# A change to a kernel

A Trainium2 kernel in raw Bass. Each change is traced through the code before it is run; then its result is given, and at the end why.

## The inputs

The reference program's inputs, by name, type and shape:

~~~text
L0_attn_Z_in: float32 [4, 256, 256]
L0_attn_A_l: float32 [32, 32]
L0_attn_r_l: float32 [1]
L0_attn_B_l: float32 [32, 32]
L0_attn_C_l: float32 [32, 32]
L0_ffn_rn_pre1: float32 [256]
L0_ffn_rn_pre2: float32 [256]
L0_ffn_rn_post1: float32 [256]
L0_ffn_rn_post2: float32 [256]
L0_ffn_rn_post: float32 [256]
L0_ffn_w_gate: float32 [256, 1024]
L0_ffn_w_up: float32 [256, 1024]
L0_ffn_w_down: float32 [1024, 256]
L0_ffn_router_w: float32 [256, 8]
L0_ffn_router_scale: float32 [256]
L0_ffn_per_expert_scale: float32 [8]
L0_ffn_we_gate: float32 [8, 256, 128]
L0_ffn_we_up: float32 [8, 256, 128]
L0_ffn_we_down: float32 [8, 128, 256]
L1_attn_w_dkv: float32 [128, 256]
L1_attn_w_q: float32 [256, 256]
L1_attn_w_uk: float32 [256, 128]
L1_attn_w_uv: float32 [256, 128]
L1_attn_w_o: float32 [256, 256]
L1_ffn_wg: float32 [256, 8]
L1_ffn_w1: float32 [8, 128, 256]
L1_ffn_w2: float32 [8, 256, 128]
~~~

## The kernel

This version passes the check below. Parts that the changes do not touch are left out, as marked.

~~~python
from collections import namedtuple
from contextlib import ExitStack
import concourse.bass as bass
from concourse import mybir
F32 = mybir.dt.float32
F32R = mybir.dt.float32r
U32 = mybir.dt.uint32
ALU = mybir.AluOpType
ACT = mybir.ActivationFunctionType
AX = mybir.AxisListType
P = 128
D = 256
TOKENS = 1024
TILES = TOKENS // P
BT = 4
BLK = BT * P
KC = D // P
E = 8
J0 = 8
U0 = J0 + E
U1 = E
LN_EPS = 1e-5
RMS_EPS = 1e-6
ROOT = float(D) ** -0.5
SA = 32
HEADS = 16
HD = D // HEADS
SLOT = 32
SEQ = 256
LAG = 2
STAGES = ["ffn0", "attn0", "ffn0", "ffn1", "attn1", "ffn1"]
NORMS = [(0, 0), (0, 1), (1, 0), (2, 0), (1, 1), (2, 1), (3, 0), (3, 1), (4, 0), (4, 1), (5, 0), (5, 1)]
HOSTED = (1, 2)
BY_ACT = 7
WA = 2 * D + 2 * P + D + D + 2 * D
W_Q, W_C, W_K, W_V, W_O = 0, 2 * D, 3 * D, 4 * D, 5 * D
PAIRS = HEADS // 2
PAIR = 2 * HD
K_ROWS = 3 * PAIR
ONE_COL = K_ROWS + 4
GROUP = 4
TURN = 6
SUM = 12
OUT_STEPS = (27, 29, 32, 34, 36, 38)
V_STEPS = (27, 44)
LN_STEPS = (57, 61)
Z_STEP = 66
HALF = PAIRS // 2
SLOTS = 8
AHEAD = 6
STACKED = 16 * 9
Stage = namedtuple("Stage", "s kind p gap k before after d0 d1")
FAR = 3.0e38
NA = 3
N_SETUP = 6
def program(nc, x_in, w0, w1, wr, pre, posts, att0, r0, ident_in, cap_in, iota_in, wa, rows_in, zeros_in, bias_in, split_out, out,
            stages=STAGES):
    with ExitStack() as ctx:
        def sb(name, shape, dt=F32):
            return ctx.enter_context(nc.sbuf_tensor(name, shape, dt))
        def sem(name):
            return ctx.enter_context(nc.semaphore(name))
        ps = ctx.enter_context(nc.psum_tensor("ps", [P, 8, 512], F32))
        x = sb("x", [P, TILES, D])
        z2 = sb("z", [P, 2, BT, D])
        zh = sb("zh", [P, KC, BLK], F32R)
        zl = sb("zl", [P, KC, BLK], F32R)
        w1_h = sb("w1_h", [P, E, 2 * D], F32R)
        w1_l = sb("w1_l", [P, E, 2 * D], F32R)
        NST = 2
# ... lines 71 to 121 left out
        with ExitStack() as first:
            def sb0(name, shape, dt=F32R):
                return first.enter_context(nc.sbuf_tensor(name, shape, dt))
# ... lines 125 to 130 left out
        bias = sb("bias", [P, 3 * P])
# ... lines 132 to 136 left out
        qs = sb("qs", [P, SLOTS, SEQ], F32R)
        ks = sb("ks", [P, SLOTS, 2, SEQ], F32R)
# ... lines 139 to 150 left out
        nmin = sb("nmin", [P, 2, 4, 2])
# ... lines 152 to 215 left out
        sel_in_s = sem("attn1_consts_loaded")
# ... lines 217 to 219 left out
        pair_s = sem("k_pair_ready")
        q_pair_s = sem("q_pair_ready")
# ... lines 222 to 234 left out
        kh_s = sem("k_hi")
        kl_s = sem("k_lo")
        v_ps = sem("v_in_psum")
        v_s = sem("v_ready")
        s_ps = sem("scores_in_psum")
        sm_s = sem("scores_biased")
# ... lines 241 to 257 left out
        yt_s = sem("attn1_tile_added")
# ... lines 259 to 273 left out
        def zt_count(p):
            return sum(1 for st in plan for b in range(2) if norm(st, b) <= p)
        def norm(st, b):
            return st.p + b * st.gap
        def last_norm(p):
            return max(i for i in range(p) if NORMS[i][1] == NORMS[p][1])
        def hosted(fb):
            return fb - 1 if fb in HOSTED else None
        def units(st, b, kind):
            return {"ffn0": U0, "ffn1": U1}[kind] * ({"ffn0": st.d0, "ffn1": st.d1}[kind] + b * (st.kind == kind))
        def before(st, b):
            return st.kind if b else st.before
        attn1_p = [st.p for st in plan if st.kind == "attn1"][0]
        blocks_before_attn1 = [st.d1 for st in plan if st.kind == "attn1"][0] if "attn1" in stages else 0
        def prepare_at(st, b):
            return 5 if b == 0 else 4
        last_ffn0 = max(st.s for st in plan if st.kind == "ffn0")
        WL = 4
        TK = 11
        PV_BANK = 5
        MISC_BANK, OUT_BANK = 6, 7
        def q_bank(b, m):
            return (3, 7 if b else 0)[m]
        def c_bank(b):
            return 2
        def k_bank(b, m):
            return ((1, MISC_BANK), (MISC_BANK, 4))[b][m]
        def v_bank(n):
            return MISC_BANK if n >= 2 else 2 + n
        def head(hd):
            return hd // 2 % SLOTS, hd % 2
        def score_bank(hd):
            return hd % 2
        def turned_bank(hd):
            return 3 + hd % 2
        def out_bank(n, t):
            return PV_BANK if t and n == 3 else OUT_BANK
        @block.sync
        def _(sp):
            def load_x(b):
                sp.dma_start(x[:, BT * b:BT * (b + 1), :],
                             x_in[BLK * b:BLK * (b + 1), :].rearrange("(t p) d -> p t d", p=P)).then_inc(x_in_s[b], 16)
            def store(lo, hi):
                sp.dma_start(out[P * lo:P * hi, :].rearrange("(t p) d -> p t d", p=P), x[:, lo:hi, :]).then_inc(out_s, 16)
            def write(b, m, kind):
                hi, lo, hi_s, lo_s = ((qh, ql, qh_s, ql_s), (kh, kl, kh_s, kl_s))[kind]
                sp.wait_ge(hi_s, 2 * b + m + 1)
                sp.wait_ge(lo_s, 2 * b + m + 1)
                for i, src in enumerate((hi, lo)):
                    sp.dma_start(split_out[kind, i, b, P * m:P * (m + 1), :], src[:, m, :].bitcast(F32))\
                      .then_inc(written_s[kind][m], 16)
            def read(h):
                n, m, i = h // 2, h % 2, h % 2
                b, cols, rows = n // 2, slice(n % 2 * SEQ, (n % 2 + 1) * SEQ), slice(P * m, P * (m + 1))
                if h >= 2:
                    sp.wait_ge(pair_s, HALF * (h - 1))
                    sp.wait_ge(q_pair_s, HALF * (h - 1))
                sp.wait_ge(written_s[0][m], 32 * (b + 1))
                for part, hl in enumerate((0, 1, 0)):
                    sp.dma_start(q_raw[PAIR * part:PAIR * (part + 1), i, :, :],
                                 split_out[0, hl, b, rows, cols].rearrange("(a r) q -> r a q", r=PAIR))\
                      .then_inc(stack_s[i], 16)
                sp.wait_ge(written_s[1][m], 32 * (b + 1))
                for part, hl in enumerate((0, 0, 1)):
                    src = split_out[1, hl, b, rows, cols].rearrange("(a e r) q -> e r a q", e=2, r=HD)
                    for e in range(2):
                        r = PAIR * part + HD * e
# ... lines 341 to 349 left out
            if "attn1" in stages:
                for b in range(2):
                    sp.wait_ge(x_s[b], last_ffn0 + 1)
                sp.dma_start(wa_raw, wa).then_inc(wa_s, 16)
                sp.dma_start(bias[:, :], bias_in).then_inc(sel_in_s, 16)
                sp.dma_start(rows_raw, rows_in).then_inc(sel_in_s, 16)
                sp.dma_start(k_raw[0:K_ROWS, :, :, :, :].rearrange("p i a e q -> p (i a e q)"),
                             zeros_in.partition_broadcast(K_ROWS)).then_inc(zero_s, 16)
                sp.wait_ge(zero_s, 16)
                for m, kind in ((0, 0), (0, 1), (1, 1), (1, 0)):
# ... lines 360 to 374 left out
        def _(pool):
# ... lines 376 to 380 left out
            def ln_scale(p):
# ... lines 382 to 389 left out
                if p:
                    pool.wait_ge(zs_s, p)
                nc.gpsimd.tensor_scalar(zs_e[:, :], mv[:, :, 1], mul, add, ALU.mult, ALU.add).then_inc(zse_s, 1)
                pool.wait_ge(zse_s, p + 1)
                if p:
# ... lines 395 to 398 left out
                if p >= BY_ACT:
                    pool.wait_ge(mean_n_s, p - BY_ACT + 1)
                    pool.wait_ge(zs_s, p + 1)
                    nc.gpsimd.tensor_tensor(shift_z[:, :], mean_n[:, :], zs[:, :], ALU.mult).then_inc(shift_z_s, 1)
            def rms(i, squares, ready, fb, mul, add):
                pool.wait_ge(squares, fb + 1)
                nc.gpsimd.tensor_scalar(ssq_e[:, i, :], ssq[:, i, :], mul, add, ALU.mult, ALU.add).then_inc(rms_e_s, 1)
                state["rms"] += 1
                pool.wait_ge(rms_e_s, state["rms"])
                nc.gpsimd.tensor_tensor(rinv[:, i, :], ssq_e[:, i, :], half[:, :], ALU.pow).then_inc(ready, 1)
            def moe_rms(fb):
                rms(1, msq_s, rm_s, fb, 1.0 / D, RMS_EPS)
            def sum_rms(fb):
                rms(2, csq_s, rc_s, fb, 4.0 / D, 4.0 * RMS_EPS)
# ... lines 413 to 434 left out
            def mask(hd):
                pool.wait_ge(exp_s, hd + 1)
                both = pbt[:, hd // 4 % 2, hd % 4, 0:2 * P].rearrange("p (c q) -> p c q", c=2)
                nc.gpsimd.affine_select(both, both, pattern=[[0, 2], [1, P]], compare_op=ALU.is_ge, fill=0.0, base=0,
                                        channel_multiplier=-1).then_inc(cap_s, 1)
            def round_pair(gp):
                h, slot = gp // HALF, gp % SLOTS
                if gp % HALF == 0:
                    pool.wait_ge(stack_s[h % 2], STACKED * (h // 2 + 1))
                if gp >= SLOTS:
                    pool.wait_ge(t_ps, 2 * (gp - SLOTS) + 2)
                nc.gpsimd.tensor_copy(ks[0:K_ROWS, slot, :, :], k_raw[0:K_ROWS, h % 2, gp % HALF, :, :]).then_inc(pair_s, 1)
            ln_scale(0)
            for st in plan:
# ... lines 449 to 479 left out
        def _(pe):
            def split3(o, lh, ll, rh, rl, start, stop, **kw):
                pe.matmul(o, lh, rh, start=start, stop=False, **kw)
                pe.matmul(o, ll, rh, start=False, stop=False, **kw)
                return pe.matmul(o, lh, rl, start=False, stop=stop, **kw)
            def transposes(p):
                pe.wait_ge(z_s, p + 1)
                if p == attn1_p + 1:
                    for done in (qh_s, ql_s):
                        pe.wait_ge(done, 2)
                    for done in (kh_s, kl_s):
                        pe.wait_ge(done, 1)
                if p == 0:
                    pe.wait_ge(ident_s, 16)
# ... lines 494 to 497 left out
                mm.then_inc(zt_s, 1)
            def logits_t(which, bank, first):
                if first:
                    pe.wait_ge(wr_split, 1)
                for kc in range(KC):
                    mm = split3(ps[:, bank, :], wr_h[:, which, kc, :], wr_l[:, which, kc, :],
                                zh[:, kc, :], zl[:, kc, :], kc == 0, kc == KC - 1)
                mm.then_inc(lgt_ps_s, 1)
            def logits(bank, n):
                pe.wait_ge(lgt_s, n + 1)
                for t in range(BT):
                    mm = pe.transpose(ps[:, bank, t * E:(t + 1) * E], lgt[:, t * P:(t + 1) * P], ident[0:E, 0:E])
                mm.then_inc(lg_ps_s, 1)
            def left_downs(st, b):
                if before(st, b) == "ffn0":
                    for i in (LAG, 1):
                        down0(units(st, b, "ffn0") - i)
                if before(st, b) == "ffn1":
                    for i in (LAG, 1):
                        down1(units(st, b, "ffn1") - i)
            def block_start(st, b):
                if before(st, b) == "ffn0":
                    pe.wait_ge(prod_s, units(st, b, "ffn0") - 1)
                if before(st, b) == "ffn1":
                    pe.wait_ge(ah1_s, units(st, b, "ffn1"))
                if before(st, b) != "attn1":
                    transposes(norm(st, b))
                left_downs(st, b)
            def split_ready(p):
                pe.wait_ge(zh_s, zt_count(p))
                pe.wait_ge(zl_s, zt_count(p))
# ... lines 529 to 625 left out
            def down1(n):
                c, slot = n % U1, (U0 * f0 + n) % NA
                pe.wait_ge(al1_s, n + 1)
                if f0 or n >= 2:
                    pe.wait_ge(acc_s, E * f0 + n - 1)
                if "attn1" in stages and n == U1 * 2:
                    pe.wait_ge(yt_s, 8)
                for t in range(BT):
                    mm = split3(ps[:, 6 - 2 * (n % 2) + t // 2, (t % 2) * D:(t % 2 + 1) * D],
                                ah[:, slot, t * P:(t + 1) * P], al[:, slot, t * P:(t + 1) * P],
                                w1_h[:, c, D:], w1_l[:, c, D:], True, True)
                mm.then_inc(down1_s, 1)
            def attn1(st):
                p = st.p
                block_start(st, 0)
                pe.wait_ge(wal_s, WL)
                split_ready(p)
                project_c(0)
                project_q(0, 0)
                project_k(0, 0)
                pe.wait_ge(acc_s, E * f0 + U1 * st.d1 - 1)
                project_k(0, 1)
                project_q(0, 1)
                project_v(0)
                project_v(1)
                transposes(p + 1)
                split_ready(p + 1)
                project_c(1)
                project_q(1, 0)
                project_k(1, 0)
                project_q(1, 1)
                project_k(1, 1)
                for s in range(4 * HEADS + SUM):
                    if s < 4 * HEADS:
                        scores(s)
                    if s % GROUP == 1 and GROUP < s < 4 * HEADS + GROUP:
                        shift_turn(s // GROUP - 1)
                    if TURN <= s < 4 * HEADS + TURN:
                        scores_t(s - TURN)
                    if s % GROUP == 0 and s >= SUM:
                        for c in range(2):
                            pv((s - SUM) // GROUP, c)
                    for n in range(3):
                        if s - HEADS * n in OUT_STEPS:
                            i = OUT_STEPS.index(s - HEADS * n)
                            (out_back, out_turn, out_project)[i % 3](n, i // 3)
                    if s in V_STEPS:
                        project_v(2 + V_STEPS.index(s))
                    if s == Z_STEP and st.after:
                        pe.wait_ge(sm_s, 4 * HEADS)
                        transposes(p + 2)
                if st.after != "ffn1":
                    for step in (out_back, out_turn, out_project):
                        step(3, 0)
                        step(3, 1)
            def project_q(b, m):
                if b and m == 0:
                    pe.wait_ge(v_s, 2)
                for kc in range(KC):
                    w = W_Q + kc * D + m * P
                    mm = split3(ps[:, q_bank(b, m), :], wa_h[:, w:w + P], wa_l[:, w:w + P], zh[:, kc, :], zl[:, kc, :],
                                kc == 0, kc == KC - 1)
                mm.then_inc(q_ps, 1)
            def project_c(b):
                if b:
                    pe.wait_ge(v_s, 1)
                for kc in range(KC):
                    w = W_C + kc * P
                    mm = split3(ps[:, c_bank(b), :], wa_h[:, w:w + P], wa_l[:, w:w + P], zh[:, kc, :], zl[:, kc, :],
                                kc == 0, kc == KC - 1)
                mm.then_inc(c_ps, 1)
            def project_k(b, m):
                pe.wait_ge(ch_s, b + 1)
                pe.wait_ge(cl_s, b + 1)
                if b and m == 0:
                    pe.wait_ge(kh_s, 2)
                    pe.wait_ge(kl_s, 2)
                w = W_K + m * P
                split3(ps[:, k_bank(b, m), :], wa_h[:, w:w + P], wa_l[:, w:w + P], ch[:, :], cl[:, :], True, True)\
                    .then_inc(k_ps, 1)
            def project_v(n):
                if n == 1:
                    pe.wait_ge(qh_s, 1)
                    pe.wait_ge(ql_s, 1)
                elif n == 2:
                    pe.wait_ge(qh_s, 4)
                    pe.wait_ge(ql_s, 4)
                    pe.wait_ge(kh_s, 4)
                    pe.wait_ge(kl_s, 4)
                elif n == 3:
                    pe.wait_ge(v_s, 3)
                for i in range(2):
                    t = 2 * (n % 2) + i
                    mm = split3(ps[:, v_bank(n), i * D:(i + 1) * D], ch[:, t * P:(t + 1) * P],
                                cl[:, t * P:(t + 1) * P], wa_h[:, W_V:W_V + D], wa_l[:, W_V:W_V + D], True, True)
                mm.then_inc(v_ps, 1)
            def scores(hd):
                slot, e = head(hd)
                if e == 0:
                    pe.wait_ge(pair_s, hd // 2 + 1)
                    pe.wait_ge(q_pair_s, hd // 2 + 1)
                if hd >= 2:
                    pe.wait_ge(sm_s, hd - 1)
                pe.matmul(ps[:, score_bank(hd), 0:P], qs[0:K_ROWS, slot, 0:P], ks[0:K_ROWS, slot, e, 0:P],
                          start=True, stop=True)
                pe.matmul(ps[:, score_bank(hd), P:3 * P], qs[0:K_ROWS, slot, P:SEQ],
                          ks[0:K_ROWS, slot, e, :], start=True, stop=True).then_inc(s_ps, 1)
            def shift_turn(g):
                if g == 0:
                    pe.wait_ge(shz_s, 2)
                    pe.wait_ge(ch_s, 2)
                    pe.wait_ge(cl_s, 2)
                    pe.wait_ge(acc_s, E * f0 + U1 * blocks_before_attn1)
                pe.wait_ge(shl_s, g + 1)
                if g:
                    pe.wait_ge(sht_s, g)
                for i in range(4):
                    mm = pe.transpose(ps[:, 2, i * P:(i + 1) * P], shift[:, g % 2, i, :], ident[:, :])
                mm.then_inc(sht_ps, 1)
            def scores_t(hd):
                slot, e = head(hd)
                bank = turned_bank(hd)
                if hd == 0:
                    pe.wait_ge(rows_s, 2)
                    pe.wait_ge(qh_s, 3)
                    pe.wait_ge(ql_s, 3)
                if hd == 1:
                    pe.wait_ge(kh_s, 4)
                    pe.wait_ge(kl_s, 4)
                pe.wait_ge(sht_s, hd // GROUP + 1)
                if hd >= 2:
                    pe.wait_ge(exp_s, hd - 1)
                pe.matmul(ps[:, bank, 0:P], ks[:, slot, e, P:SEQ], qs[:, slot, P:SEQ],
                          start=True, stop=True)
                pe.matmul(ps[:, bank, P:3 * P], ks[:, slot, e, 0:P], qs[:, slot, :],
                          start=True, stop=True).then_inc(t_ps, 1)
            def pv(g, c):
                n, gi = divmod(g, 4)
                if c == 0:
                    pe.wait_ge(cap_s, GROUP * (g + 1))
                    if gi == 0:
                        pe.wait_ge(v_s, n + 1)
                    if g:
                        pe.wait_ge(ot_s, g)
                for j in range(4):
                    o = ps[SLOT * j:SLOT * (j + 1), PV_BANK, g % 2 * SEQ + c * P:(g % 2 + 1) * SEQ]
                    mm = pe.matmul(o, va[:, 2 * (n % 2) + c, 4 * gi + j, :],
                                   pbt[:, g % 2, j, P * (1 - c):P * (3 - 2 * c)], start=c == 0, stop=c == 1,
                                   skip_group_check=True, tile_position=(0, SLOT * j))
                if c == 1:
                    mm.then_inc(pv_ps, 1)
            def out_back(n, t):
                pe.wait_ge(ot_s, 4 * (n + 1))
                if n == 3:
                    pe.wait_ge(yt_s, 2 * n)
                elif 2 * n + t:
                    pe.wait_ge(yt_s, 2 * n + t)
                for g in range(4):
                    mm = pe.transpose(ps[:, out_bank(n, t), g * P:(g + 1) * P], ot[n % 2][:, g, t * P:(t + 1) * P],
                                      ident[:, :])
                mm.then_inc(ob_ps, 1)
            def out_turn(n, t):
                pe.wait_ge(on_s, 2 * n + t + 1)
                for kc in range(KC):
                    mm = pe.transpose(ps[:, out_bank(n, t), kc * P:(kc + 1) * P], on[:, t, kc * P:(kc + 1) * P],
                                      ident[:, :])
                mm.then_inc(o2_ps, 1)
            def out_project(n, t):
                pe.wait_ge(oth_s, 2 * n + t + 1)
                pe.wait_ge(otl_s, 2 * n + t + 1)
                for kc in range(KC):
                    w = W_O + kc * D
                    mm = split3(ps[:, out_bank(n, t), 0:D], oth[n][:, t, kc, :], otl[n][:, t, kc, :],
                                wa_h[:, w:w + D], wa_l[:, w:w + D], kc == 0, kc == KC - 1)
                mm.then_inc(y_ps, 1)
            def attn0_mt(a, i):
                z = z2[:, a, :, :]
                if i == 0:
                    pe.wait_ge(z_s, NORMS.index((1, a)) + 1)
                    pe.wait_ge(a0_set, 3)
                else:
                    pe.wait_ge(mt_s, 2 * a + 1)
                for c in range(2):
                    for t in range(2):
                        mm = pe.matmul(ps[:, 7, c * D + t * P:c * D + (t + 1) * P],
                                       z[:, 2 * i + t, c * P:(c + 1) * P], m0[:, t, :], start=True, stop=True)
                mm.then_inc(mt_ps_s, 1)
            def attn0_px(a):
                pe.wait_ge(tk, TK * routed["ffn0", HOSTED[a]] + 1)
                for i in range(2):
                    mm = pe.matmul(ps[0:SA, 6, i * D:(i + 1) * D], pt[:, :], z2[0:SA, a, 2 * i, :], start=True, stop=True)
                mm.then_inc(px_ps_s, 1)
            def attn0_scores(a, i):
                pe.wait_ge(px_s, a + 1)
                if i:
                    pe.wait_ge(mt_s, 2 * a + 2)
                for c in range(2):
                    mm = pe.matmul(ps[:, 6 + i, c * D:(c + 1) * D], z2[0:SA, a, 2 * i, c * P:(c + 1) * P],
                                   pxs[:, i, :], start=True, stop=True)
                mm.then_inc(sc_ps_s, 1)
            def attn0_out(a, i):
                pe.wait_ge(mt_s, 2 * a + i + 1)
                pe.wait_ge(att_s, 2 * a + i + 1)
                pe.wait_ge(attz_s, 2 * a + i + 1)
                for dt in range(2):
                    for c in range(2):
                        mm = pe.matmul(ps[:, 6 + i, dt * D:(dt + 1) * D], mt[:, i, c, dt * P:(dt + 1) * P],
                                       att[:, i, c, :], start=c == 0, stop=c == 1)
                mm.then_inc(o0_s, 1)
# ... lines 835 to 843 left out
        def _(act):
            def weights_hi(u):
                act.wait_ge(stage_s[u % NST], 16 * (u // NST + 1))
                raw = stage[:, u % NST, :]
                if u < U0:
                    if u == 0:
                        act.wait_ge(pre_s, 16)
                    for kc in range(KC):
                        nc.scalar.activation(w0u_h[:, u, kc, :, :], raw[:, kc * D:(kc + 1) * D], ACT.Copy,
                                             scale=pre_c[:, int(u >= J0), kc:kc + 1])
                    nc.scalar.activation(w0d_h[:, u, :], raw[:, 2 * D:3 * D], ACT.Copy).then_inc(w_hi, 1)
                else:
                    nc.scalar.activation(w1_h[:, u - U0, :], raw[:, 0:2 * D], ACT.Copy).then_inc(w_hi, 1)
            def normalise(p):
                b = NORMS[p][1]
                act.wait_ge(shift_z_s, p - BY_ACT + 1)
                act.wait_ge(zt_s, zt_count(last_norm(p)))
                for t in range(BT):
                    a = nc.scalar.activation(z2[:, b, t, :], x[:, BT * b + t, :], ACT.Identity, bias=shift_z[:, t:t + 1],
                                             scale=zs[:, t:t + 1])
                a.then_inc(z_s, 1)
            def z_hi(p):
                act.wait_ge(zt_s, zt_count(p))
                for kc in range(KC):
                    a = nc.scalar.activation(zh[:, kc, :], ps[:, kc, :], ACT.Copy)
                a.then_inc(zh_s, 1)
            def squares(i, src, wait, before, done):
                act.wait_ge(*wait)
                if before[1]:
                    act.wait_ge(*before)
                for t in range(BT):
                    a = nc.scalar.activation(sq[:, t, :], src(t), ACT.Square, accum_out=ssq[:, i, t:t + 1])
                a.then_inc(done, 1)
            def logits_t_out(n, bank):
                act.wait_ge(lgt_ps_s, n + 1)
                nc.scalar.activation(lgt, ps[0:E, bank, :], ACT.Copy).then_inc(lgt_s, 1)
            def exps(n):
                act.wait_ge(lsh_s, n + 1)
                nc.scalar.activation(lex[:, :, :], lsh[:, :, :], ACT.Exp).then_inc(lex_s, 1)
            def gelu(n):
                act.wait_ge(gu_s, n + 1)
                if n >= 2:
                    act.wait_ge(prod_s, n - 1)
                nc.scalar.activation(gel[:, n % 2, :], ps[:, 2 * (n % 2), :], ACT.Gelu_apprx_tanh).then_inc(gelu_s, 1)
            def act_hi(n):
                act.wait_ge(prod_s, n + 1)
                if n >= NA:
                    act.wait_ge(down_s, n - NA + 1)
                nc.scalar.activation(ah[:, n % NA, :], act32[:, n % 2, :], ACT.Copy).then_inc(ah_s, 1)
            def moe_squares(fb):
                squares(1, lambda t: macc[:, t, :], (acc_s, E * (fb + 1)), (dsq_s, fb + 1), msq_s)
            def sum_squares(fb):
                squares(2, lambda t: comb[:, t, :], (comb_s, fb + 1), (msq_s, fb + 1), csq_s)
            def left_hi(st, b):
                if before(st, b) == "ffn0":
                    act_hi(units(st, b, "ffn0") - 1)
# ... lines 900 to 935 left out
            def ffn1(st):
                p, k = st.p, st.k
                for b in range(2):
                    for c in range(U1):
# ... lines 940 to 970 left out
                        if fb == 1 and c in (4, 5) and "attn1" in stages:
                            act.wait_ge(sel_in_s, 32)
                            slots = slice((c - 4) * SLOTS // 2, (c - 3) * SLOTS // 2)
                            nc.scalar.activation(ks[K_ROWS:P, slots, :, :].rearrange("p s e q -> p s (e q)"),
                                                 rows_raw.rearrange("p (o q) -> p o q", o=1)
                                                 .broadcast_to([P - K_ROWS, SLOTS // 2, 2 * SEQ]), ACT.Copy).then_inc(rows_s, 1)
            def q_hi(b, m):
                act.wait_ge(q_ps, 2 * b + m + 1)
                if b:
                    act.wait_ge(written_s[0][m], 32)
                nc.scalar.activation(qh[:, m, :], ps[:, q_bank(b, m), :], ACT.Copy, scale=-(HD ** -0.5)).then_inc(qh_s, 1)
            def c_hi(b):
                act.wait_ge(c_ps, b + 1)
                nc.scalar.activation(ch[:, :], ps[:, c_bank(b), :], ACT.Copy).then_inc(ch_s, 1)
            def k_hi(b, m):
                act.wait_ge(k_ps, 2 * b + m + 1)
                if b:
                    act.wait_ge(written_s[1][m], 32)
                nc.scalar.activation(kh[:, m, :], ps[:, k_bank(b, m), :], ACT.Copy).then_inc(kh_s, 1)
            def v_out(n):
                act.wait_ge(v_ps, n + 1)
                act.wait_ge(wal_s, WL + 2)
                if n >= 2:
                    act.wait_ge(pv_ps, 4 * (n - 1))
                t = 2 * (n % 2)
                nc.scalar.activation(va[:, t:t + 2, :, 0:HD], ps[:, v_bank(n), :].rearrange("p (t h d) -> p t h d", t=2, d=HD),
                                     ACT.Copy).then_inc(v_s, 1)
            def attn1(st):
                p = st.p
# ... lines 1000 to 1037 left out
                if st.after != "ffn1":
                    out_hi(3, 0)
                    out_hi(3, 1)
            def round_q(gp):
                h, slot = gp // HALF, gp % SLOTS
                if gp % HALF == 0:
                    act.wait_ge(stack_s[h % 2], STACKED * (h // 2 + 1))
                if gp >= SLOTS:
                    act.wait_ge(t_ps, 2 * (gp - SLOTS) + 2)
                nc.scalar.activation(qs[0:K_ROWS, slot, :], q_raw[0:K_ROWS, h % 2, gp % HALF, :], ACT.Copy)\
                  .then_inc(q_pair_s, 1)
            def shift_out(g):
                slot, _ = head(GROUP * g)
                act.wait_ge(sht_ps, g + 1)
                if g >= SLOTS // 2:
                    act.wait_ge(t_ps, GROUP * (g - SLOTS // 2 + 1))
                nc.scalar.activation(qs[K_ROWS:P, slot:slot + 2, :],
                                     ps[K_ROWS:P, 2, :].rearrange("p (a q) -> p a q", a=2), ACT.Copy).then_inc(sht_s, 1)
            def probs(hd):
                act.wait_ge(t_ps, hd + 1)
                if hd >= 8:
                    act.wait_ge(pv_ps, hd // GROUP - 1)
                nc.scalar.activation(pbt[:, hd // GROUP % 2, hd % GROUP, :], ps[:, turned_bank(hd), 0:3 * P], ACT.Exp,
                                     scale=-1.0).then_inc(exp_s, 1)
            def out_t(g):
                act.wait_ge(pv_ps, g + 1)
                if g >= 8:
                    act.wait_ge(ob_ps, 2 * (g // 4 - 1))
                nc.scalar.activation(ot[g // 4 % 2][:, g % 4, :], ps[:, PV_BANK, g % 2 * SEQ:(g % 2 + 1) * SEQ], ACT.Copy).then_inc(ot_s, 1)
            def out_hi(n, t):
                act.wait_ge(o2_ps, 2 * n + t + 1)
                nc.scalar.activation(oth[n][:, t, :, :].rearrange("p c q -> p (c q)"), ps[:, out_bank(n, t), 0:D], ACT.Copy)\
                  .then_inc(oth_s, 1)
            def attn0_mt(a, i):
                act.wait_ge(mt_ps_s, 2 * a + i + 1)
                nc.scalar.activation(mt[:, i, :, :], ps[:, 7, :], ACT.Copy).then_inc(mt_s, 1)
            def attn0_relu(a, i):
                act.wait_ge(sc_ps_s, 2 * a + i + 1)
                nc.scalar.activation(att[:, i, :, :], ps[:, 6 + i, :], ACT.Relu).then_inc(att_s, 1)
# ... lines 1077 to 1089 left out
        def _(dve):
            steps = {"tk": 0}
            step = sem("setup_dve")
            V = nc.vector
# ... lines 1094 to 1107 left out
            def router_weights():
                dve.wait_ge(const_s, 16 * N_SETUP)
                dve.wait_ge(pre_s, 16)
                dve.wait_ge(setup_pool, 3)
                for kc in range(KC):
                    V.tensor_scalar(wr_raw[:, 0, kc, :], wr_raw[:, 0, kc, :], pre_c[:, 2, kc:kc + 1], ROOT,
                                    ALU.mult, ALU.mult).then_inc(step, 1)
                dve.wait_ge(step, KC)
                V.tensor_copy(wr_h[:, :, :, 0:E], wr_raw[:, :, :, :]).then_inc(step, 1)
                dve.wait_ge(step, 1 + KC)
                V.tensor_tensor(wr_l[:, :, :, 0:E], wr_raw[:, :, :, :], wr_h[:, :, :, 0:E].bitcast(F32),
                                ALU.subtract).then_inc(wr_split, 1)
# ... lines 1120 to 1148 left out
            def z_lo(p):
                dve.wait_ge(zh_s, zt_count(p))
                for kc in range(KC):
                    i = V.tensor_tensor(zl[:, kc, :], ps[:, kc, :], zh[:, kc, :].bitcast(F32), ALU.subtract)
                i.then_inc(zl_s, 1)
            def tstep(i):
                i.then_inc(tk, 1)
                steps["tk"] += 1
            def tdone():
                dve.wait_ge(tk, steps["tk"])
            def take_logits(n, bank):
                dve.wait_ge(lg_ps_s, n + 1)
                tstep(V.tensor_copy(lg[:, :, :].rearrange("p t e -> p (t e)"), ps[:, bank, 0:BT * E]))
            def shift_logits(n, top):
# ... lines 1163 to 1180 left out
                tstep(V.tensor_reduce(selm[:, :, :], eq[:, :, :, 0:top], AX.X, ALU.add))
            def expert_weights(n, kind, slot):
                dve.wait_ge(lex_s, n + 1)
                tdone()
# ... lines 1185 to 1196 left out
                else:
                    V.tensor_scalar(gs1[:, :, :], gs[:, :, :], 1.0, None, ALU.add).then_inc(step, 1)
                    steps["f1"] = steps.get("f1", 0) + 1
                    dve.wait_ge(step, 1 + KC + 2 * steps["f1"] - 1)
# ... lines 1201 to 1203 left out
                assert steps["tk"] == TK * (n + 1)
            def accumulate(sums, ready, count, total, e, base, slot, n_tk):
                dve.wait_ge(ready, count)
                if e == 0:
# ... lines 1208 to 1218 left out
            def acc0(n):
                fb, c = divmod(n, U0)
                if c < J0:
                    return
                e = c - J0
                if e == 0 and fb:
                    dve.wait_ge(mn_s, fb)
                accumulate(macc, down_s, n + 1, E * fb + e, e, 6 if e % 2 == 0 else 4, fb % 2,
                           TK * (routed["ffn0", fb] + 1))
            def product(n):
                dve.wait_ge(gelu_s, n + 1)
                if n >= 2:
                    dve.wait_ge(ah_s, n - 1)
                    dve.wait_ge(al_s, n - 1)
                V.tensor_tensor(act32[:, n % 2, :], gel[:, n % 2, :], ps[:, 2 * (n % 2) + 1, :], ALU.mult)\
                 .then_inc(prod_s, 1)
            def act_lo(n):
                dve.wait_ge(ah_s, n + 1)
                if n >= NA:
                    dve.wait_ge(down_s, n - NA + 1)
                V.tensor_tensor(al[:, n % NA, :], act32[:, n % 2, :], ah[:, n % NA, :].bitcast(F32), ALU.subtract)\
                 .then_inc(al_s, 1)
            def dense_norm(fb):
                dve.wait_ge(rd_s, fb + 1)
                if fb:
                    dve.wait_ge(fin_s, fb)
                for t in range(BT):
                    i = V.scalar_tensor_tensor(comb[:, t, :], ps[:, 4 + t // 2, (t % 2) * D:(t % 2 + 1) * D],
                                               rinv[:, 0, t:t + 1], post_b[:, 0:D], ALU.mult, ALU.mult)
                i.then_inc(dn_s, 1)
            def moe_norm(fb):
                dve.wait_ge(rm_s, fb + 1)
                dve.wait_ge(dn_s, fb + 1)
                if fb:
                    dve.wait_ge(x_s[(fb - 1) % 2], x_count(fb - 1))
                for t in range(BT):
                    i = V.scalar_tensor_tensor(tmp[:, t, :], macc[:, t, :], rinv[:, 1, t:t + 1],
                                               post_b[:, D:2 * D], ALU.mult, ALU.mult)
                i.then_inc(mn_s, 1)
                dve.wait_ge(mn_s, fb + 1)
                V.tensor_tensor(comb[:, :, :], comb[:, :, :], tmp[:, :, :], ALU.add).then_inc(comb_s, 1)
            def finish0(fb, b):
                dve.wait_ge(rc_s, fb + 1)
                dve.wait_ge(comb_s, fb + 1)
                for t in range(BT):
                    i = V.scalar_tensor_tensor(tmp[:, t, :], comb[:, t, :], rinv[:, 2, t:t + 1],
                                               post_b[:, 2 * D:3 * D], ALU.mult, ALU.mult)
                i.then_inc(fin_s, 1)
                dve.wait_ge(fin_s, fb + 1)
                xb = x[:, BT * b:BT * (b + 1), :]
                V.tensor_tensor(xb, xb, tmp[:, :, :], ALU.add).then_inc(x_s[b], 1)
            def x_count(fb):
                return [st.s for st in plan if st.kind == "ffn0" and st.k == fb // 2 * 2][0] + 1
            def left_lo(st, b):
                left_acc(st, b, 3)
                if before(st, b) == "ffn0":
                    act_lo(units(st, b, "ffn0") - 1)
            def left_acc(st, b, i):
                if before(st, b) == "ffn0":
                    acc0(units(st, b, "ffn0") - i)
                if before(st, b) == "ffn1":
                    acc1(units(st, b, "ffn1") - i)
            def prepare(p, part):
                if p < norms and not (part and p >= BY_ACT):
                    (normalise if part else ln_stats)(p)
# ... lines 1284 to 1386 left out
            def stage_of(fb):
                return [st.s for st in plan if st.kind == "ffn1" and st.k == fb // 2 * 2][0]
# ... lines 1389 to 1407 left out
            def q_lo(b, m):
                dve.wait_ge(qh_s, 2 * b + m + 1)
                if b:
                    dve.wait_ge(written_s[0][m], 32)
                V.scalar_tensor_tensor(ql[:, m, :], ps[:, q_bank(b, m), :], -(HD ** -0.5), qh[:, m, :].bitcast(F32),
                                       ALU.mult, ALU.subtract).then_inc(ql_s, 1)
            def c_lo(b):
                dve.wait_ge(ch_s, b + 1)
                V.tensor_tensor(cl[:, :], ps[:, c_bank(b), :], ch[:, :].bitcast(F32), ALU.subtract).then_inc(cl_s, 1)
            def k_lo(b, m):
                dve.wait_ge(kh_s, 2 * b + m + 1)
                if b:
                    dve.wait_ge(written_s[1][m], 32)
                V.tensor_tensor(kl[:, m, :], ps[:, k_bank(b, m), :], kh[:, m, :].bitcast(F32), ALU.subtract)\
                 .then_inc(kl_s, 1)
            def attn1(st):
                p = st.p
# ... lines 1425 to 1439 left out
                k_lo(1, 1)
                for s in range(4 * HEADS + SUM):
                    if s < 4 * HEADS:
                        bias_min(s)
                    if s % GROUP == GROUP - 1 and s < 4 * HEADS:
                        shift_hi(s // GROUP)
                        shift_lo(s // GROUP)
                    for n in range(3):
                        for t in range(2):
                            if s - HEADS * n == OUT_STEPS[3 * t] + 1:
                                out_norm(n, t)
                            if s - HEADS * n == OUT_STEPS[3 * t + 1] + 2:
                                out_lo(n, t)
                            if s - HEADS * n == OUT_STEPS[3 * t + 2] + 1:
                                out_add(p, n, t)
                    if s in LN_STEPS:
                        prepare(p + 2, LN_STEPS.index(s))
                if st.after != "ffn1":
                    for t in range(2):
                        out_norm(3, t)
                    for t in range(2):
                        out_lo(3, t)
                    for t in range(2):
                        out_add(p, 3, t)
            def bias_min(hd):
                dve.wait_ge(s_ps, hd + 1)
                if hd == 0:
                    dve.wait_ge(sel_in_s, 32)
                for c, (lo, hi) in enumerate(((0, P), (P, 3 * P))):
                    s = ps[:, score_bank(hd), lo:hi]
                    i = V.tensor_tensor_reduce(s, s, bias[:, lo:hi], 1.0, FAR, ALU.add, ALU.min,
                                               nmin[:, hd // GROUP % 2, hd % GROUP // 2 * 2 + c, hd % 2:hd % 2 + 1])
                i.then_inc(sm_s, 1)
            def shifts(g):
                cols = shift[:, g % 2, :, :]
                return nmin[:, g % 2, :, :], cols[:, :, K_ROWS:K_ROWS + 2], cols[:, :, K_ROWS + 2:K_ROWS + 4]
            def shift_hi(g):
                m, hi, lo = shifts(g)
                dve.wait_ge(sm_s, GROUP * (g + 1))
                if g == 0:
                    dve.wait_ge(shz_s, 2)
                if g >= 2:
                    dve.wait_ge(sht_ps, g - 1)
                V.tensor_copy(hi.bitcast(F32R), m).then_inc(shh_s, 1)
            def shift_lo(g):
                m, hi, lo = shifts(g)
                dve.wait_ge(shh_s, g + 1)
                V.tensor_tensor(lo, m, hi, ALU.subtract).then_inc(shl_s, 1)
            def out_norm(n, t):
                c = 2 * n + t + 1
                dve.wait_ge(ob_ps, c)
                if c > 2:
                    dve.wait_ge(o2_ps, c - 2)
                o = ps[:, out_bank(n, t), :].rearrange("p (h s) -> p h s", s=SLOT)
                V.reciprocal(rec[:, t, :], o[:, :, HD]).then_inc(rec_s, 1)
                dve.wait_ge(rec_s, c)
                V.tensor_tensor(on[:, t, :].rearrange("p (h d) -> p h d", d=HD), o[:, :, 0:HD],
                                rec[:, t, :].rearrange("p (h o) -> p h o", o=1).broadcast_to([P, HEADS, HD]),
                                ALU.mult).then_inc(on_s, 1)
            def out_lo(n, t):
                dve.wait_ge(oth_s, 2 * n + t + 1)
                V.tensor_tensor(otl[n][:, t, :, :].rearrange("p c q -> p (c q)"), ps[:, out_bank(n, t), 0:D],
                                oth[n][:, t, :, :].rearrange("p c q -> p (c q)").bitcast(F32), ALU.subtract)\
                 .then_inc(otl_s, 1)
            def out_add(p, n, t):
                c = 2 * n + t + 1
                dve.wait_ge(y_ps, c)
                xt = x[:, 2 * n + t, :]
                V.tensor_tensor(xt, xt, ps[:, out_bank(n, t), 0:D], ALU.add).then_inc(yt_s, 1)
                if t == 1 and n % 2:
                    dve.wait_ge(yt_s, c)
                    V.memset(mark[:, :], 0.0).then_inc(x_s[n // 2], 1)
            def attn0_setup():
                dve.wait_ge(const_s, 16 * N_SETUP)
                for t in range(2):
                    i = V.tensor_scalar(m0[:, t, :], ident[:, :], r0c[:, 0:1], None, ALU.mult)
                i.then_inc(a0_set, 1)
                dve.wait_ge(a0_set, 1)
                V.tensor_copy(m0[0:SA, 0, 0:SA], a0[:, 0:SA]).then_inc(a0_set, 1)
                dve.wait_ge(pt_ps_s, 1)
                V.tensor_copy(pt[:, :], ps[0:SA, 7, 0:SA]).then_inc(a0_set, 1)
            def attn0_xz(a):
                dve.wait_ge(z_s, NORMS.index((1, a)) + 1)
                xb = x[:, BT * a:BT * (a + 1), :]
                V.tensor_tensor(xb, xb, z2[:, a, :, :], ALU.add).then_inc(xz_s, 1)
            def attn0_px(a):
                dve.wait_ge(px_ps_s, a + 1)
                V.tensor_copy(pxs[:, :, :].rearrange("p s d -> p (s d)"), ps[0:SA, 6, :]).then_inc(px_s, 1)
            def attn0_corner(a, i):
                dve.wait_ge(att_s, 2 * a + i + 1)
                V.tensor_tensor(att[96:P, i, 1, D - 1:D], att[96:P, i, 1, D - 1:D], cap_c[96:P, :], ALU.min)                 .then_inc(attz_s, 1)
            def attn0_add(a, i):
                dve.wait_ge(o0_s, 2 * a + i + 1)
                dve.wait_ge(xz_s, a + 1)
                xb = x[:, BT * a + 2 * i:BT * a + 2 * i + 2, :]
                V.tensor_tensor(xb, xb, ps[:, 6 + i, :].rearrange("p (t d) -> p t d", t=2), ALU.add)                 .then_inc(x_s[a] if i else upd_s, 1)
            prepare(0, 0)
            prepare(0, 1)
# ... lines 1538 to 1541 left out
def kernel(**inputs):
# ... lines 1543 to 1571 left out
    bias = np.concatenate([far[:P, :P], far[P:, :]], axis=1)
    arrays = {
        "x": a["L0_attn_Z_in"].reshape(TOKENS, D), "w0": w0, "w1": w1, "wr": wr, "pre": pre, "posts": posts,
        "att0": att0, "r0": a["L0_attn_r_l"], "ident": np.eye(P, dtype=np.float32), "cap": cap,
        "iota": np.tile(np.arange(E, dtype=np.float32), BT), "wa": wa,
# ... lines 1577 to 1580 left out
    args = [nc.dram_tensor(f"in_{k}_dram", v.shape, mybir.dt.from_np(v.dtype), kind="ExternalInput").ap()
            for k, v in arrays.items()]
    out = nc.dram_tensor("out_dram", (TOKENS, D), F32, kind="ExternalOutput").ap()
    split_out = nc.dram_tensor("split_out", (2, 2, 2, D, BLK), F32, kind="Internal").ap()
# ... lines 1585 to 1588 left out
~~~

## The check

Each version is built for the chip and then run in the instruction-level simulator with its race detector on. The run must end, and the outputs must be finite and agree with the reference within bounds. A version can fail by a data race, a semaphore race, a deadlock, NaN or inf, wrong values, a read of memory that it has not written, or a refusal by the build. The simulator fills memory that was never written with NaN and refuses most reads of bytes that still belong to an earlier tile. The race detector takes semaphore waits and drains, with what follows from them, as order. Queue order serves between TensorE's matmuls and transposes, except in the row-tile case below; on another engine it does not order a compute instruction's write after an earlier compute instruction's read, whatever the distance. It also counts as data races, when nothing orders them, two engines on one PSUM bank and 32-partition quadrant, reads included; two matmuls from different row tiles of one tiling mode into one bank and quadrant; and two Pool instructions in which different Q7 cores both read or both write the same 16 partitions, the cores being counted from each operand's start partition. A wait on an engine's compute instruction covers its earlier compute instructions. Most reads of SBUF or PSUM bytes last written under another tensor's name are refused, padding included.

## Change 1, to the kernel above

~~~diff
--- before.py
+++ after.py
@@ -42,7 +42,7 @@
 TURN = 6
 SUM = 12
 OUT_STEPS = (27, 29, 32, 34, 36, 38)
-V_STEPS = (27, 44)
+V_STEPS = (25, 41)
 LN_STEPS = (57, 61)
 Z_STEP = 66
 HALF = PAIRS // 2
@@ -299,11 +299,14 @@
         def k_bank(b, m):
             return ((1, MISC_BANK), (MISC_BANK, 4))[b][m]
         def v_bank(n):
-            return MISC_BANK if n >= 2 else 2 + n
+            return OUT_BANK if n >= 2 else 2 + n
         def head(hd):
             return hd // 2 % SLOTS, hd % 2
-        def score_bank(hd):
-            return hd % 2
+        def pair_scores(gp):
+            return ps[:, MISC_BANK, gp % 2 * SEQ:(gp % 2 + 1) * SEQ], ps[:, gp % 2, :]
+        def head_scores(hd):
+            first, second = pair_scores(hd // 2)
+            return first[:, hd % 2 * P:(hd % 2 + 1) * P], second[:, hd % 2 * SEQ:(hd % 2 + 1) * SEQ]
         def turned_bank(hd):
             return 3 + hd % 2
         def out_bank(n, t):
@@ -656,8 +659,8 @@
                 project_q(1, 1)
                 project_k(1, 1)
                 for s in range(4 * HEADS + SUM):
-                    if s < 4 * HEADS:
-                        scores(s)
+                    if s < 4 * HEADS and s % 2 == 0:
+                        scores(s // 2)
                     if s % GROUP == 1 and GROUP < s < 4 * HEADS + GROUP:
                         shift_turn(s // GROUP - 1)
                     if TURN <= s < 4 * HEADS + TURN:
@@ -710,26 +713,27 @@
                 elif n == 2:
                     pe.wait_ge(qh_s, 4)
                     pe.wait_ge(ql_s, 4)
-                    pe.wait_ge(kh_s, 4)
-                    pe.wait_ge(kl_s, 4)
                 elif n == 3:
-                    pe.wait_ge(v_s, 3)
+                    pe.wait_ge(yt_s, 2)
                 for i in range(2):
                     t = 2 * (n % 2) + i
                     mm = split3(ps[:, v_bank(n), i * D:(i + 1) * D], ch[:, t * P:(t + 1) * P],
                                 cl[:, t * P:(t + 1) * P], wa_h[:, W_V:W_V + D], wa_l[:, W_V:W_V + D], True, True)
                 mm.then_inc(v_ps, 1)
-            def scores(hd):
-                slot, e = head(hd)
-                if e == 0:
-                    pe.wait_ge(pair_s, hd // 2 + 1)
-                    pe.wait_ge(q_pair_s, hd // 2 + 1)
-                if hd >= 2:
-                    pe.wait_ge(sm_s, hd - 1)
-                pe.matmul(ps[:, score_bank(hd), 0:P], qs[0:K_ROWS, slot, 0:P], ks[0:K_ROWS, slot, e, 0:P],
-                          start=True, stop=True)
-                pe.matmul(ps[:, score_bank(hd), P:3 * P], qs[0:K_ROWS, slot, P:SEQ],
-                          ks[0:K_ROWS, slot, e, :], start=True, stop=True).then_inc(s_ps, 1)
+            def scores(gp):
+                slot = gp % SLOTS
+                first, second = pair_scores(gp)
+                pe.wait_ge(pair_s, gp + 1)
+                pe.wait_ge(q_pair_s, gp + 1)
+                if gp == 0:
+                    for done in (kh_s, kl_s):
+                        pe.wait_ge(done, 3)
+                if gp >= 2:
+                    pe.wait_ge(sm_s, 2 * gp - 2)
+                both = ks[0:K_ROWS, slot, :, :]
+                pe.matmul(first, qs[0:K_ROWS, slot, 0:P], both[:, :, 0:P], start=True, stop=True)
+                pe.matmul(second, qs[0:K_ROWS, slot, P:SEQ], both.rearrange("p e q -> p (e q)"),
+                          start=True, stop=True).then_inc(s_ps, 1)
             def shift_turn(g):
                 if g == 0:
                     pe.wait_ge(shz_s, 2)
@@ -776,6 +780,8 @@
                     mm.then_inc(pv_ps, 1)
             def out_back(n, t):
                 pe.wait_ge(ot_s, 4 * (n + 1))
+                if t == 0 and n < 2:
+                    pe.wait_ge(v_s, 3 + n)
                 if n == 3:
                     pe.wait_ge(yt_s, 2 * n)
                 elif 2 * n + t:
@@ -1462,11 +1468,10 @@
                     for t in range(2):
                         out_add(p, 3, t)
             def bias_min(hd):
-                dve.wait_ge(s_ps, hd + 1)
+                dve.wait_ge(s_ps, hd // 2 + 1)
                 if hd == 0:
                     dve.wait_ge(sel_in_s, 32)
-                for c, (lo, hi) in enumerate(((0, P), (P, 3 * P))):
-                    s = ps[:, score_bank(hd), lo:hi]
+                for c, (s, lo, hi) in enumerate(zip(head_scores(hd), (0, P), (P, 3 * P))):
                     i = V.tensor_tensor_reduce(s, s, bias[:, lo:hi], 1.0, FAR, ALU.add, ALU.min,
                                                nmin[:, hd // GROUP % 2, hd % GROUP // 2 * 2 + c, hd % 2:hd % 2 + 1])
                 i.then_inc(sm_s, 1)
~~~

### Trace

**Step 1. Hunks in order.**
- `V_STEPS` goes from (27, 44) to (25, 41): the trips at which `project_v(2)` and `project_v(3)` issue.
- `v_bank(n)` for n >= 2 moves from bank 6 to bank 7. `score_bank` gives way to `pair_scores` and `head_scores`: the first-row scores of a pair go to bank 6, columns 0:256 or 256:512 by gp parity, and the second-row scores fill bank 0 or 1.
- `attn1` loop: `scores(s // 2)` on even s only.
- `project_v(2)` loses the `kh_s`/`kl_s` waits for 4; `project_v(3)` waits `yt_s` 2 in place of `v_s` 3.
- `scores(gp)`: two matmuls per pair, one `s_ps` per pair, waits on `pair_s`, `q_pair_s`, `kh_s`/`kl_s` 3 and `sm_s` 2*gp-2.
- `out_back`: new wait on `v_s` 3+n for t == 0, n < 2.
- `bias_min`: waits `s_ps` hd//2+1 and reads and writes the new slices.

**Step 2. Shapes and operand rules of the new matmuls.** `both` is [48, 2, 256]. The first matmul streams `both[:, :, 0:P]`, 2 x 128 = 256 columns, into 256 columns of bank 6. The second streams 512 columns into 512 fp32 of bank 0 or 1, exactly one 2 KiB bank. Stationaries are `qs[0:48, slot, 0:128]` and `[128:256]`, 128 columns each. The first has a two-level moving pattern against a flat output; the element counts agree. All these fit the limits.

**Step 3. Slices seen by bias_min.** For hd=0: bank 6 cols 0:128, bank 0 cols 0:256. hd=1: bank 6 cols 128:256, bank 0 cols 256:512. hd=2: bank 6 cols 256:384, bank 1 cols 0:256. hd=63: gp=31, bank 6 cols 384:512, bank 1 cols 256:512. The widths 128 and 256 match `bias[:, 0:P]` and `bias[:, P:3*P]`. The indexing gives the right values.

**Step 4. Counts.** `s_ps` reaches 32; `bias_min(63)` waits 32. `sm_s` still rises once per head to 64, which the `Z_STEP` wait expects. `shift_hi(g)` waits `sm_s` 4(g+1), and heads 4g..4g+3 belong to pairs 2g and 2g+1, issued by s=4g+2, ahead of `shift_turn(g)` at s=4g+5. No cycle comes from these counts.

**Step 5. Does every scores(gp) write wait for the DVE to leave its banks?** Banks 0 and 1 first. `scores(2)` writes bank 0, last used by pair 0 (heads 0, 1), and waits `sm_s` 2. `scores(3)` writes bank 1, waits `sm_s` 4, and pair 1 is heads 2, 3. `scores(31)` waits 60, covering heads 0..59, through pair 29. That is right for a bank used on alternate pairs.

Bank 6 is used by every pair, however. Trip s=0: `scores(0)` writes bank 6 cols 0:256 and bank 0, then `s_ps` = 1. `bias_min(0)` has `dve.wait_ge(s_ps, hd // 2 + 1)`, a wait for 1, so VectorE may now read and write bank 6 cols 0:128. Trip s=1: PE issues nothing here, because `scores` needs even s, `shift_turn` needs s > 4, `scores_t` needs s >= 6 and `pv` needs s >= 12. Trip s=2: `scores(1)` waits `pair_s` 2 and `q_pair_s` 2; the `sm_s` wait stands under `if gp >= 2`. It writes bank 6 cols 256:512 over all 128 partitions. Nothing there waits for `bias_min(0)` or `bias_min(1)`.

**Step 6. Could another wait order these indirectly?** `pair_s` comes from `round_pair`, whose waits are `stack_s` and, for gp >= 8, `t_ps`. `q_pair_s` comes from `round_q`, with the same two kinds of wait. For gp=1 neither involves `sm_s`. In the other direction, `bias_min(0)` waits only `s_ps` 1 and `sel_in_s` 32, so it does not wait for `scores(1)`. The placement of the round calls in Pool's and ScalarE's `attn1` is left out; the printed helper bodies carry no `sm_s` dependence.

A middle trip: `scores(3)` at s=6. `shift_turn(0)` at s=5 waited `shl_s` 1, hence `sm_s` 4: heads 0..3. `scores(3)` adds only a wait for 4. Pair 2 (heads 4, 5) was released by `s_ps` 3 at s=4, so `bias_min(4)` is in bank 6 cols 0:128 while PE writes cols 256:512. In the last case, `scores(31)` at s=62 waits 60, and `shift_turn(14)` at s=61 needs `sm_s` 60; head 61 of pair 30 remains free to run against it. `scores_t(55)` at s=61 waits `exp_s` 54, which reaches `sm_s` no further than its group, 56.

Column ranges differ, but the Trainium skill's page "PSUM — Partial Sum Buffer" states that a TensorE write together with a VectorE access to one bank and quadrant collides even at disjoint columns. The check counts this as a data race. In the earlier version heads alternated between whole banks 0 and 1 with `sm_s >= hd - 1`, so the same bank was always released first; here the two halves of bank 6 do not give that separation.

**Step 7. Bank 6 on entry.** `k_bank(1, 0)` is bank 6, the third k projection. `scores(0)` waits `kh_s` and `kl_s` for 3, so both readers have left. Bank 0 held q(0,1), then transposes; bank 1 held k(0,0), then transposes. `split_ready(p + 1)` covers the split of both. Entry is closed.

**Step 8. V projections in bank 7.** `project_v(2)` at s=25 follows q(1,1) in bank 7 and waits `qh_s`/`ql_s` 4. The dropped k waits concerned bank 6 and `ch`/`cl` readers; bank 6 is no longer written here, and bank 4 is guarded by `scores_t(1)`. `v_out(2)` waits `pv_ps` 4; pv group 3 is issued at s=24. `out_back(0, 0)` at s=27 waits `v_s` 3, so bank 7 has been read. `project_v(3)` at s=41 follows `out_project(0, 1)` at 38 and waits `yt_s` 2, which closes DVE's read. Its `v_out(3)` waits `pv_ps` 8, from s=40; `out_back(1, 0)` at 43 waits `v_s` 4. ScalarE's and VectorE's exact placements are partly left out, but these printed dependencies form no cycle.

**Step 9. Tail.** At s=66 `pe.wait_ge(sm_s, 4 * HEADS)` precedes transposes into banks 0 and 1, and also releases bank 6 before later FFN writes. No further hazard shows.

**Step 10. Weighing.** The values and counts look sound, and no deadlock appears in printed lines. The fault is bank 6: `scores(1)` and `bias_min(0)` have no order, and this recurs for almost every pair. It should be met at the first two pairs as a PSUM bank conflict between TensorE and VectorE, reported as a data race.

Verdict before the run: it fails with a data race (chance of passing: 4 in 100).

### Result

The version failed with a data race.

~~~text
PsumBankConflict: PSUM bank conflict (core 0): DVE READ(ps) and the earlier PE WRITE(ps) both use PSUM bank 6, partitions 0-31, and nothing orders them: the earlier instruction is PE instruction #2056 and engine DVE is only synchronized with PE instructions through #2055.
Prior Instruction I-3161 :  PE Matmult wait:S[q_pair_ready]>=2 out=[dt.float32@ps_set+3328:[[4096, 128], [1, 256]]] in=[dt.float32r@ks_set+512:[[4096, 96], [256, 2], [1, 128]], dt.float32r@qs_set+256:[[2048, 96], [1, 128]]] start_tensor_calc=True stop_tensor_calc=True tile_size=(128, 128) tile_position=(0, 0) 
Current Instruction I-6927 : DVE TENSOR_TENSOR_REDUCE_ADD_MIN wait:S[attn1_consts_loaded]>=32 out=[dt.float32@ps_set+3072:[[4096, 128], [1, 128]], dt.float32@nmin_set:[[16, 128], [1, 1]]] in=[dt.float32@ps_set+3072:[[4096, 128], [1, 128]], dt.float32@bias_set:[[384, 128], [1, 128]], 300000000000000000000000000000000000000, 1] isa_opcode=174 verify=True op_name=TENSOR_TENSOR_REDUCE_ADD_MIN rd1_en=True subdim=0 shape=CustomDveShape.TTSS imm2=0.0 row=1 perf_max=0 stateful=False 
~~~

## Trying a fix

Step 5 found this fault: PE #2056, with its `q_pair_ready` wait for 2, is the first matmul of `scores(1)`; `bias_min(0)` reads bank 6 and knows PE only through #2055. `wait_ge(sm_s, 2 * gp - 2)` counts to pair gp-2, but bank 6 needs pair gp-1 finished: `sm_s` 2*gp from gp 1.

~~~diff
--- before.py
+++ after.py
@@ -729,6 +729,6 @@
                     for done in (kh_s, kl_s):
                         pe.wait_ge(done, 3)
-                if gp >= 2:
-                    pe.wait_ge(sm_s, 2 * gp - 2)
+                if gp:
+                    pe.wait_ge(sm_s, 2 * gp)
                 both = ks[0:K_ROWS, slot, :, :]
                 pe.matmul(first, qs[0:K_ROWS, slot, 0:P], both[:, :, 0:P], start=True, stop=True)
~~~

`scores(gp)` now starts after both heads of pair gp-1, so bank 6 is never shared, and banks 0 and 1 are covered too. Deadlock is the new risk: at s=2*gp PE waits for `bias_min(2*gp-1)`, which needs `s_ps` gp from trip 2*gp-2, and VectorE's printed work before it needs only earlier PE trips. What remains is the moved V projections, whose ScalarE placement is left out, and orders that once came from odd heads' `s_ps`. Chance of passing: 82 in 100.

The patched version passed the check.

The run confirms that the patched version ends without a race or deadlock and within bounds; it was not run on a chip. The wait cures the fault and keeps one pair of matmuls per `scores(gp)`. It also holds back `second`, whose bank needed only `2 * gp - 2`, so that overlap with `bias_min` of pair gp-1 is given up. Issuing `second` first, still behind the wait for `2 * gp - 2`, then placing the new wait before `first` and moving the `s_ps` increment to `first`, would keep it; that form is untested.

## Why change 1 failed

One PSUM bank and quadrant may not be shared by TensorE and VectorE without order, disjoint columns included; the rule comes from the check and the PSUM page. Before the change, heads alternated between banks 0 and 1 and `sm_s` at hd-1 covered the last head in the same bank.

A chip would be harmed where the accesses overlap: by the PSUM page, status 1004 with mostly wrong read data (not run).

The trace in hindsight. The forecast was right. Steps 5 and 6 decided it.

Step 2 is false: "`both` is [48, 2, 256]" and "`qs[0:48, slot, 0:128]`" should have 96 rows, since HD = 16, `PAIR` = 32 and `K_ROWS` = 3 * 32; the message prints 96 as well. The conclusion on column counts stands. Step 8 is loose in saying that the dropped k waits concerned "`ch`/`cl` readers": `kh_s` and `kl_s` are raised by `k_hi` and `k_lo`, which read the k projection's bank (and `kh`), not `ch` or `cl`. Its conclusion on bank 6 does not depend on this.

The flat output against a two-level moving pattern was left with matching counts; the build accepted that matmul, and the patched version gave right values with it. Step 6 left the placement of the round calls open, and the failing run confirms that nothing there ordered this pair. The failing run did not test the absence of deadlock in step 8, which rested partly on left-out lines. The patched version passed with the moved V projections unchanged, which bears that out in the simulator, with the stronger `sm_s` wait in place.

To carry over. When score slices of successive pairs are packed into one PSUM bank, check that each TensorE write is ordered after the last VectorE access to that bank in the quadrants that it writes; a wait sized for two alternating banks lags one pair behind, and disjoint columns do not help.
